# A change to a kernel

A Trainium2 kernel in Tile for eight cores. Each change is traced through the code before it is run; then its result is given, and at the end why.

## The inputs

From the reference program:

~~~python
kernel_name = 'mk_sandwich_d1_jaxref_r2_2a031b'
~~~

The reference program's inputs, by name, type and shape, before any split over the cores:

~~~text
L0_attn_x: bfloat16 [4, 2048, 512]
L0_attn_Wq: bfloat16 [512, 512]
L0_attn_bq: bfloat16 [512]
L0_attn_Wk: bfloat16 [512, 512]
L0_attn_bk: bfloat16 [512]
L0_attn_Wv: bfloat16 [512, 512]
L0_attn_bv: bfloat16 [512]
L0_attn_Wo: bfloat16 [512, 512]
L0_attn_bo: bfloat16 [512]
L0_ffn_weight: bfloat16 [512, 512]
L0_ffn_bias: bfloat16 [512]
L0_ffn_so_conv_w: bfloat16 [128, 4]
L0_ffn_so_conv_b: bfloat16 [128]
L0_ffn_so_gamma: bfloat16 [128]
L0_ffn_so_beta: bfloat16 [128]
L0_ffn_so_lin_w: bfloat16 [512, 128]
L0_ffn_so_lin_b: bfloat16 [512]
L0_ffn_si_conv_w: bfloat16 [128, 4]
L0_ffn_si_conv_b: bfloat16 [128]
L0_ffn_si_gamma: bfloat16 [128]
L0_ffn_si_beta: bfloat16 [128]
L0_ffn_si_lin_w: bfloat16 [512, 128]
L0_ffn_si_lin_b: bfloat16 [512]
~~~

## The kernel

This version passes the check below.

~~~python
from contextlib import ExitStack
import ml_dtypes
import numpy as np
from concourse import bass, mybir
from concourse.libnrt import ArmIdentity
from concourse.kernels.custom_comms.operand import get_peer_info
F32 = mybir.dt.float32
BF = mybir.dt.bfloat16
ACT = mybir.ActivationFunctionType
ALU = mybir.AluOpType
AX = mybir.AxisListType
POOL = mybir.EngineType.Pool
GROUP = [list(range(8))]
D = 512
EPS = 1e-5
NT = 8
_PHYS = {ArmIdentity(k, n=128).logical: ArmIdentity(k, n=128) for k in range(128)}
def route(arm, rank):
    peer = _PHYS[arm.logical - arm.logical % 8 + rank]
    return get_peer_info(arm.pa, peer.pa)
def input_shard_spec():
    return {"L0_attn_x": (("core_a", "core_b"), None, None)}
def kernel(tc, ins, outs):
    nc = tc.nc
    out = outs[0]
    bf16 = ml_dtypes.bfloat16
    pid = nc.sync.partition_id()
    half = pid % 2
    ident_np = np.eye(128, dtype=np.float32)
    tri = np.where(np.arange(128)[None, :] > np.arange(128)[:, None], -100.0, 0.0)
    masks_np = np.zeros((2, 128, 256), np.float32)
    masks_np[:, :, :128] = tri
    masks_np[0, :, 128:] = -100.0
    sel_np = (np.arange(32)[None, :] == (np.arange(128)[:, None] // 4)).astype(np.float32)
    const_np = np.concatenate([ident_np, 100.0 * ident_np, sel_np], axis=1).astype(bf16)
    const_d = nc.inline_tensor(const_np)
    masks_d = nc.inline_tensor(masks_np.astype(bf16))
    with ExitStack() as st:
        cp = st.enter_context(tc.tile_pool(name="const", bufs=1))
        ps = st.enter_context(tc.psum_pool(name="ps", bufs=1))
        wk = st.enter_context(tc.tile_pool(name="wk", bufs=2))
        dp = st.enter_context(tc.tile_pool(name="dp", bufs=1, space=bass.MemoryType.DRAM))
        def pe_bank(tag, bufs, dt=F32):
            return ps.tile([128, 512 if dt == F32 else 1024], dt, tag=tag, bufs=bufs, name=tag)
        E = lambda: pe_bank("e", 4)
        A = lambda: pe_bank("acc", 2)
        TP = lambda: pe_bank("tp", 2, BF)
        xin = ins["L0_attn_x"]
        xv = xin[0].rearrange("(i two p) d -> p i two d", two=2, p=128)
        xall = cp.tile([128, NT, D], BF, name="xall")
        for i, n in ((0, 1), (1, 1), (2, 2), (4, 2), (6, 2)):
            sl = slice(i, i + n)
            nc.sync.dma_start(out=xall[:, sl, :].unsqueeze(2), in_=xv[:, sl, bass.ds(half, 1), :])
        const = cp.tile([128, 288], BF, name="constt")
        nc.scalar.dma_start(out=const[:], in_=const_d[:])
        ident = const[:, 0:128]
        ident100 = const[:, 128:256]
        sel = const[:, 256:288]
        def wload(eng, name):
            t = cp.tile([128, 4, D], BF, tag=name, name=name)
            eng.dma_start(out=t[:], in_=ins[name].rearrange("(c p) d -> p c d", p=128))
            return t
        wk_t = wload(nc.scalar, "L0_attn_Wk")
        biases = cp.tile([128, 12], BF, name="biases")
        for i, n in enumerate(("bk", "bv", "bq")):
            nc.sync.dma_start(
                out=biases[:, 4 * i : 4 * i + 4], in_=ins[f"L0_attn_{n}"].rearrange("(c p) -> p c", p=128),
                allow_slow_non_contiguous=True,
            )
        wv_t = wload(nc.sync, "L0_attn_Wv")
        wo_t = wload(nc.sync, "L0_attn_Wo")
        bo_bc = cp.tile([128, D], BF, name="bo_bc")
        nc.sync.dma_start(out=bo_bc[:], in_=ins["L0_attn_bo"][:].partition_broadcast(128))
        wq_t = wload(nc.sync, "L0_attn_Wq")
        mask = cp.tile([128, 256], BF, name="mask")
        nc.sync.dma_start(out=mask[:], in_=masks_d[bass.ds(half, 1), :, :].rearrange("a p k -> (a p) k"))
        mhalf = cp.tile([128, 16], F32, name="mhalf")
        nc.gpsimd.memset(mhalf[:], -0.5)
        def rstd_of(mv, n):
            r = wk.tile([128, n], F32, tag=f"rstd{n}", bufs=4, name="rstd")
            nc.vector.tensor_scalar(r[:], mv[:, :, 1], EPS, None, ALU.add)
            nc.gpsimd.tensor_tensor(r[:], r[:], mhalf[:, 0:n], ALU.pow)
            return r
        def moments(src):
            bs = wk.tile([128, 6], F32, tag="bs", bufs=4, name="bs")
            mv = wk.tile([128, 1, 2], F32, tag="mv1", bufs=4, name="mv1")
            nc.vector.bn_stats(bs[:], src)
            nc.vector.bn_aggr(mv[:, 0, :], bs[:])
            return mv
        kO = [cp.tile([128, 4, 512], BF, name=f"kO{g}") for g in range(2)]
        kX = [cp.tile([128, 4, 512], BF, name=f"kX{g}") for g in range(2)]
        vO = [cp.tile([128, 4, D], BF, name=f"vO{g}") for g in range(2)]
        vX = [cp.tile([128, 4, D], BF, name=f"vX{g}") for g in range(2)]
        qT = [cp.tile([128, 4, 512], BF, name=f"qT{g}") for g in range(2)]
        xnT = [cp.tile([128, 4, 512], BF, tag=f"xnT{g}", name=f"xnT{g}") for g in range(2)]
        gath = [dp.tile([8, 128, D], BF, name=f"gath{j}") for j in range(NT)]
        stats = cp.tile([128, 8, 36], F32, name="stats")
        cc = st.enter_context(
            tc.collective(
                replica_groups=GROUP, sems=5 + NT,
                shared_outs=[t[:] for t in (*kX, *vX, stats, *gath)],
            )
        )
        def proj(wt, g, dst, bias, scl):
            for m in range(4):
                p = E()
                for c in range(4):
                    nc.tensor.matmul(p[:], wt[:, c, m * 128 : (m + 1) * 128], xnT[g][:, c, :], start=c == 0, stop=c == 3)
                nc.scalar.activation(dst[:, m, :], p[:], ACT.Relu, bias=bias[:, m : m + 1], scale=scl)
        def value(g, vT):
            for t in range(4):
                p = A()
                for c in range(4):
                    nc.tensor.matmul(p[:], vT[:, c, t * 128 : (t + 1) * 128], wo_t[:, c, :], start=c == 0, stop=c == 3)
                nc.vector.tensor_tensor(vO[g][:, t, :], p[:], bo_bc[:], ALU.add)
        def send(sem, dst, src):
            for arm in tc.SwitchCoreId([POOL], n=128):
                to = route(arm, (arm.logical % 8) ^ 1)
                cc.remote_dma(
                    dst[:], src[:], remote_sem=sem, pid=to.peer_pid, routing_id=to.peer_routing_id,
                    dma_engine_mask=to.peer_dma_mask,
                )
        for s in range(NT):
            mv = moments(xall[:, s, :])
            r = rstd_of(mv, 1)
            xn = wk.tile([128, D], BF, tag="xn", bufs=4, name="xn")
            nc.vector.tensor_scalar(xn[:], xall[:, s, :], mv[:, 0, 0:1], r[:], ALU.subtract, ALU.mult)
            tp = TP()
            for c in range(4):
                nc.tensor.transpose(tp[:, c * 128 : (c + 1) * 128], xn[:, c * 128 : (c + 1) * 128], ident)
            nc.scalar.copy(
                xnT[s // 4][:, :, (s % 4) * 128 : (s % 4 + 1) * 128], tp[:, 0:512].rearrange("p (c n) -> p c n", c=4)
            )
            if s == 3:
                bias_f = cp.tile([128, 12], F32, name="bias_f")
                scale = 1.0 / float(np.sqrt(np.float32(D)))
                nc.gpsimd.tensor_copy(bias_f[:, 0:8], biases[:, 0:8])
                nc.gpsimd.tensor_scalar(bias_f[:, 8:12], biases[:, 8:12], scale, None, ALU.mult)
        bk, bv, bqs = bias_f[:, 0:4], bias_f[:, 4:8], bias_f[:, 8:12]
        x1 = cp.tile([128, NT, D], F32, name="x1")
        x2 = cp.tile([128, NT, D], BF, name="x2")
        full = cp.tile([128, NT, D], BF, name="full")
        stat = cp.tile([128, 2, 18], F32, name="stat")
        pts = {}
        def banks_of(j):
            n0, n1 = min(j + 1, 4), max(j - 3, 0)
            lo = [(0, 0, n0), (1, 0, n0)]
            hi = [(0, 1, n1), (1, 1, n1)]
            out_ = [lo] if n0 <= 2 else [[lo[0]], [lo[1]]]
            if n1:
                out_ += [hi] if n1 <= 2 else [[hi[0]], [hi[1]]]
            return out_
        def scores(j):
            plan = banks_of(j)
            pm = wk.tile([128, 4], F32, tag="pm", bufs=3, name="pm")
            banks = []
            for b, parts in enumerate(plan):
                e = E()
                w = 0
                for ox, g, n in parts:
                    kt = (kX if ox else kO)[g]
                    diag = 4 * g + n - 1 == j
                    for c in range(4):
                        nc.tensor.matmul(
                            e[:, w : w + n * 128], qT[j // 4][:, c, (j % 4) * 128 : (j % 4 + 1) * 128], kt[:, c, 0 : n * 128],
                            start=c == 0, stop=c == 3 and not diag,
                        )
                    w += n * 128
                    if diag:
                        nc.tensor.matmul(e[:, w - 128 : w], ident100, mask[:, ox * 128 : ox * 128 + 128], start=False, stop=True)
                nc.vector.tensor_reduce(pm[:, b : b + 1], e[:, 0:w], AX.X, ALU.max)
                banks.append((e, w))
            nb = len(plan)
            nm = wk.tile([128, 1], F32, tag="nm", bufs=3, name="nm")
            nc.vector.tensor_reduce(nm[:], pm[:, 0:nb], AX.X, ALU.max, negate=True)
            pr = wk.tile([128, 2048], BF, tag="pr", bufs=2, name="pr")
            sm = wk.tile([128, 4], F32, tag="sm", bufs=3, name="sm")
            w0 = 0
            for b, (e, w) in enumerate(banks):
                nc.scalar.activation(pr[:, w0 : w0 + w], e[:, 0:w], ACT.Exp, bias=nm[:], scale=1.0, accum_out=sm[:, b : b + 1])
                w0 += w
            rs = wk.tile([128, 1], F32, tag="rs", bufs=3, name="rs")
            nc.vector.tensor_reduce(rs[:], sm[:, 0:nb], AX.X, ALU.add)
            nc.vector.reciprocal(rs[:], rs[:])
            pts[j] = (pr, rs)
        def attend(j):
            pr, rs = pts.pop(j)
            blocks = [(ox, g, t) for parts in banks_of(j) for ox, g, n in parts for t in range(n)]
            nblk = len(blocks)
            pT = wk.tile([128, 16, 128], BF, tag="pT", bufs=2, name="pT")
            for b0 in range(0, nblk, 8):
                n = min(8, nblk - b0)
                tp = TP()
                for i in range(n):
                    nc.tensor.transpose(tp[:, i * 128 : (i + 1) * 128], pr[:, (b0 + i) * 128 : (b0 + i + 1) * 128], ident)
                src = tp[:, 0 : n * 128].rearrange("p (n k) -> p n k", k=128)
                nc.vector.tensor_copy(pT[:, b0 : b0 + n, :], src)
            y = A()
            for b, (ox, g, t) in enumerate(blocks):
                nc.tensor.matmul(y[:], pT[:, b, :], (vX if ox else vO)[g][:, t, :], start=b == 0, stop=b == nblk - 1)
            o = wk.tile([128, D], F32, tag="o", bufs=2, name="o")
            nc.scalar.activation(o[:], y[:], ACT.Relu, scale=rs[:])
            mv = moments(o[:])
            r = rstd_of(mv, 1)
            nc.vector.tensor_scalar(o[:], o[:], mv[:, 0, 0:1], r[:], ALU.subtract, ALU.mult)
            (nc.vector if j == NT - 1 else nc.gpsimd).tensor_tensor(x1[:, j, :], o[:], xall[:, j, :], ALU.add)
            mv2 = moments(x1[:, j, :])
            r2 = rstd_of(mv2, 1)
            nc.vector.tensor_scalar(x2[:, j, :], x1[:, j, :], mv2[:, 0, 0:1], r2[:], ALU.subtract, ALU.mult)
        def turn(j):
            tp = TP()
            for c in range(4):
                nc.tensor.transpose(tp[:, c * 128 : (c + 1) * 128], x2[:, j, c * 128 : (c + 1) * 128], ident)
            nc.scalar.copy(x2T[j // 4][:, :, (j % 4) * 128 : (j % 4 + 1) * 128], tp[:, 0:512].rearrange("p (c n) -> p c n", c=4))
        def conv(k, j0, j1):
            n = (j1 - j0) * 128
            at = (j0 % 4) * 128
            for b in range(2):
                p = A()
                for c in range(4):
                    nc.tensor.matmul(p[:, 0:n], band[b][:, c, :], x2T[j0 // 4][:, c, at : at + n], start=c == 0, stop=c == 3)
                nc.vector.bn_stats(stat[:, b, k * 6 : k * 6 + 6], p[:, 0:n])
                nc.scalar.copy(xc[b][:, j0 * 128 : j1 * 128], p[:, 0:n])
        def dense(j):
            p = A()
            for c in range(4):
                nc.tensor.matmul(p[:], x2T[j // 4][:, c, (j % 4) * 128 : (j % 4 + 1) * 128], w_t[:, c, :], start=c == 0, stop=c == 3)
            nc.scalar.copy(full[:, j, :], p[:])
        vT = [wk.tile([128, 4, 512], BF, tag="vT", bufs=1, name="vT") for g in range(1)]
        proj(wk_t, 0, kO[0], bk, 1.0)
        proj(wv_t, 0, vT[0], bv, 1.0)
        send(cc.sems[0], kX[0], kO[0])
        value(0, vT[0])
        proj(wq_t, 0, qT[0], bqs, scale)
        send(cc.sems[1], vX[0], vO[0])
        w_t = wload(nc.sync, "L0_ffn_weight")
        rows = cp.tile([1, 3, D], BF, name="rows")
        for i, n in enumerate(["L0_ffn_so_lin_b", "L0_ffn_si_lin_b", "L0_ffn_bias"]):
            nc.sync.dma_start(out=rows[:, i, :], in_=ins[n][:].unsqueeze(0))
        ones = cp.tile([1, 128], BF, name="ones")
        nc.vector.memset(ones[:], 1.0)
        small = cp.tile([128, 2, 6], BF, name="small")
        small_f = cp.tile([128, 2, 6], F32, name="small_f")
        lws = cp.tile([128, 2, 4, 128], BF, name="lws")
        band = [cp.tile([128, 4, 128], BF, name=f"band{b}") for b in range(2)]
        linT = [cp.tile([128, D], BF, name=f"linT{b}") for b in range(2)]
        for i, b in enumerate(("so", "si")):
            for at, n, name in (
                (0, 4, ins[f"L0_ffn_{b}_conv_w"].rearrange("g f -> (g f)").rearrange("(c p) -> p c", p=128)),
                (4, 1, ins[f"L0_ffn_{b}_gamma"].rearrange("(c p) -> p c", p=128)),
                (5, 1, ins[f"L0_ffn_{b}_beta"].rearrange("(c p) -> p c", p=128)),
            ):
                nc.sync.dma_start(out=small[:, i, at : at + n], in_=name, allow_slow_non_contiguous=True)
            nc.sync.dma_start(out=lws[:, i], in_=ins[f"L0_ffn_{b}_lin_w"].rearrange("(c p) g -> p c g", p=128))
        def ffn_weights():
            nc.gpsimd.tensor_copy(small_f[:], small[:])
            for i in range(2):
                nc.gpsimd.memset(band[i][:], 0.0)
                for c in range(4):
                    nc.gpsimd.tensor_scalar(band[i][:, c, 32 * c : 32 * c + 32], sel, small_f[:, i, c : c + 1], None, ALU.mult)
                tp = TP()
                for c in range(4):
                    nc.tensor.transpose(tp[:, c * 128 : (c + 1) * 128], lws[:, i, c, :], ident)
                nc.scalar.copy(linT[i][:], tp[:, 0:512])
        proj(wk_t, 1, kO[1], bk, 1.0)
        cc.wait_inc(cc.sems[0], 16, acquire=[kX[0][:]])
        cc.wait_inc(cc.sems[1], 16, acquire=[vX[0][:]])
        scores(0)
        vT1 = wk.tile([128, 4, 512], BF, tag="vT", bufs=1, name="vT1")
        proj(wv_t, 1, vT1, bv, 1.0)
        send(cc.sems[2], kX[1], kO[1])
        scores(1)
        attend(0)
        value(1, vT1)
        send(cc.sems[3], vX[1], vO[1])
        scores(2)
        attend(1)
        proj(wq_t, 1, qT[1], bqs, scale)
        x2T = [cp.tile([128, 4, 512], BF, tag=f"xnT{g}", name=f"x2T{g}") for g in range(2)]
        xc = [cp.tile([128, 1024], F32, tag=("L0_attn_Wv", "L0_attn_Wq")[b], name=f"xc{b}") for b in range(2)]
        scores(3)
        attend(2)
        cc.wait_inc(cc.sems[2], 16, acquire=[kX[1][:]])
        cc.wait_inc(cc.sems[3], 16, acquire=[vX[1][:]])
        ffn_weights()
        turn(0)
        scores(4)
        dense(0)
        attend(3)
        turn(1)
        for j in range(4, NT):
            if j + 1 < NT:
                scores(j + 1)
            if j > 4:
                turn(j - 2)
            else:
                turn(2)
            dense(j - 3)
            if j == 5:
                conv(0, 0, 4)
            attend(j)
        turn(6)
        conv(1, 4, 7)
        for j in range(5, 7):
            dense(j)
        turn(7)
        conv(2, 7, 8)
        inc = cc.remote_dma_broadcast_einops(
            stats[:], stat[:].rearrange("p b s -> p (b s)"), remote_sem=cc.sems[4], repeat="R p f -> S p R f"
        )
        cc.wait_inc(cc.sems[4], inc, acquire=[stats[:]])
        dense(7)
        warm = wk.tile([128, 1], F32, tag="warm", bufs=1, name="warm")
        nc.scalar.activation(warm[:], mhalf[:, 0:1], ACT.Gelu)
        mvs = wk.tile([128, 2, 2], F32, tag="mvs", bufs=1, name="mvs")
        for b in range(2):
            flat = wk.tile([128, 144], F32, tag="flat", name="flat")
            nc.vector.tensor_copy(flat[:].rearrange("p (r s) -> p r s", s=18), stats[:, :, b * 18 : b * 18 + 18])
            nc.vector.bn_aggr(mvs[:, b, :], flat[:])
        r = rstd_of(mvs, 2)
        sc = wk.tile([128, 2], F32, tag="sc", bufs=1, name="sc")
        bi = wk.tile([128, 2], F32, tag="bi", bufs=1, name="bi")
        nc.vector.tensor_tensor(sc[:], r[:], small_f[:, :, 4], ALU.mult)
        nc.vector.tensor_tensor(bi[:], mvs[:, :, 0], sc[:], ALU.mult)
        nc.vector.tensor_tensor(bi[:], small_f[:, :, 5], bi[:], ALU.subtract)
        xaT = [cp.tile([128, 1024], BF, name=f"xa{b}") for b in range(2)]
        for hf in range(2):
            cols = slice(hf * 512, (hf + 1) * 512)
            for b in range(2):
                nc.scalar.activation(xaT[b][:, cols], xc[b][:, cols], ACT.Gelu, bias=bi[:, b : b + 1], scale=sc[:, b : b + 1])
        outv = out.rearrange("b (j r) d -> j b (r d)", r=256)
        is0 = pid == 0
        units = {}
        def begin(u):
            j, b = u // 2, u % 2
            lp = E()
            nc.tensor.matmul(lp[:], xaT[b][:, j * 128 : (j + 1) * 128], linT[b][:], start=True, stop=False)
            nc.tensor.matmul(lp[:], ones[:], rows[:, b, :], start=False, stop=True)
            m8 = wk.tile([128, 8], F32, tag="m8", bufs=8, name="m8")
            nc.vector.max(m8[:], lp[:])
            nm = wk.tile([128, 1], F32, tag="fnm", bufs=3, name="fnm")
            nc.vector.tensor_scalar(nm[:], m8[:, 0:1], -1.0, None, ALU.mult)
            e8 = wk.tile([128, 8], F32, tag="m8", bufs=8, name="e8")
            nc.scalar.activation(e8[:], m8[:], ACT.Exp, bias=nm[:])
            e = wk.tile([128, D], F32, tag="ex", bufs=5, name="ex")
            sm = wk.tile([128, 1], F32, tag="fsm", bufs=5, name="fsm")
            nc.scalar.activation(e[:], lp[:], ACT.Exp, bias=nm[:], accum_out=sm[:])
            exg = wk.tile([128, D], BF, tag="exg", bufs=5, name="exg")
            eng, by = (nc.gpsimd, x2) if b else (nc.vector, full)
            eng.tensor_tensor(exg[:], e[:], by[:, j, :], ALU.mult)
            units[u] = [e, sm, exg, e, e8]
        def knock(u, on_dve):
            unit = units[u]
            left, top = unit[3:]
            e1 = wk.tile([128, D], F32, tag="left", bufs=5, name="left")
            if on_dve:
                nc.vector.match_replace(e1[:], top[:], left[:], -1.0)
            else:
                sg = wk.tile([128, D], BF, tag="sg", bufs=4, name="sg")
                nc.scalar.activation(sg[:], left[:], ACT.Sign, bias=top[:, 7:8], scale=-1.0)
                nc.gpsimd.tensor_tensor(e1[:], left[:], sg[:], ALU.mult)
            m8 = wk.tile([128, 8], F32, tag="m8", bufs=8, name="m8")
            nc.vector.max(m8[:], e1[:])
            unit[3:] = e1, m8
        def close(u):
            e, sm, exg, _, top = units[u]
            gk = wk.tile([128, D], BF, tag="gk", bufs=4, name="gk")
            nc.vector.scalar_tensor_tensor(gk[:], e[:], top[:, 7:8], exg[:], ALU.is_ge, ALU.mult)
            rc = wk.tile([128, 1], F32, tag="rc", bufs=3, name="rc")
            nc.vector.reciprocal(rc[:], sm[:])
            dg = wk.tile([128, 128], BF, tag="dg", bufs=4, name="dg")
            nc.scalar.activation(dg[:], ident, ACT.Copy, scale=rc[:])
            units[u] = gk, dg
        def finish(j):
            (go, dgo), (gi, dgi) = units.pop(2 * j), units.pop(2 * j + 1)
            tp = pe_bank("tp", 2)
            for c in range(4):
                nc.tensor.matmul(tp[:, c * 128 : (c + 1) * 128], gi[:, c * 128 : (c + 1) * 128], dgi[:], start=True, stop=True)
            xsT = wk.tile([128, D], BF, tag="xsT", bufs=2, name="xsT")
            nc.scalar.copy(xsT[:], tp[:])
            o = A()
            nc.tensor.matmul(o[:], ones[:], rows[:, 2, :], start=True, stop=False)
            nc.tensor.matmul(o[:], dgo[:], go[:], start=False, stop=False)
            for c in range(4):
                nc.tensor.matmul(o[:], xsT[:, c * 128 : (c + 1) * 128], w_t[:, c, :], start=False, stop=c == 3)
            mv = moments(o[:])
            r = rstd_of(mv, 1)
            nb = wk.tile([128, 1], F32, tag="nb", bufs=3, name="nb")
            nc.vector.scalar_tensor_tensor(nb[:], mv[:, 0, 0:1], -1.0, r[:], ALU.mult, ALU.mult)
            y = wk.tile([128, D], F32, tag="o", bufs=2, name="y")
            nc.scalar.activation(y[:], o[:], ACT.Identity, bias=nb[:], scale=r[:])
            ob = wk.tile([128, D], BF, tag="ob", bufs=3, name="ob")
            last = j == NT - 1
            (nc.vector if last else nc.gpsimd).tensor_tensor(ob[:], y[:], x1[:, j, :], ALU.add)
            gv = gath[j][:].rearrange("(b h) p d -> b (h p d)", h=2)
            if not last:
                inc = cc.remote_dma_broadcast_einops(
                    gath[j][:], ob[:], remote_sem=cc.sems[5 + j], repeat="R p f -> S R p f"
                )
                cc.wait_inc(cc.sems[5 + j], inc, acquire=[gath[j][:]])
                nc.sync.dma_start(out=outv[j], in_=gv, cond=is0)
                return
            nc.sync.dma_start(out=outv[j, 0, 0 : 128 * D].rearrange("(p d) -> p d", d=D), in_=ob[:])
            for arm in tc.SwitchCoreId([POOL], n=128):
                rank = arm.logical % 8
                if rank:
                    to = route(arm, 0)
                    cc.remote_dma(
                        gath[j][rank], ob[:], remote_sem=cc.sems[5 + j], pid=to.peer_pid, routing_id=to.peer_routing_id,
                        dma_engine_mask=to.peer_dma_mask,
                    )
                else:
                    n = sum(
                        bin(get_peer_info(_PHYS[arm.logical + r].pa, arm.pa).peer_dma_mask).count("1") for r in range(1, 8)
                    )
                    cc.wait_inc(cc.sems[5 + j], n, acquire=[gath[j][:]])
            nc.sync.dma_start(out=outv[j, 1:4], in_=gv[1:4], cond=is0)
            nc.sync.dma_start(out=outv[j, 0:1, 128 * D :], in_=gv[0:1, 128 * D :], cond=is0)
        nu = 2 * NT
        for t in range(nu + 5):
            if t - 5 >= 0 and (t - 5) % 2:
                finish((t - 5) // 2)
            if 0 <= t - 3 < nu:
                knock(t - 3, False)
                close(t - 3)
            if 0 <= t - 2 < nu:
                knock(t - 2, False)
            if 0 <= t - 1 < nu:
                knock(t - 1, (t - 1) % 2 == 1)
            if t < nu:
                begin(t)
~~~

## The check

Each version is built for the chip and then run in the instruction-level simulator with its race detector on. The run must end, and the outputs must be finite and agree with the reference within bounds. A version can fail by a data race, a semaphore race, a deadlock, NaN or inf, wrong values, a read of memory that it has not written, or a refusal by the build. The simulator fills memory that was never written with NaN and refuses most reads of bytes that still belong to an earlier tile. Tile gives a tile its slot at its first write; tiles of one tag take their slots in the order in which the code first writes them, while other ready work may be reordered; a deadlock over slots is found when the kernel is built.

## Change 1, to the kernel above

~~~diff
--- before.py
+++ after.py
@@ -13,6 +13,9 @@
 GROUP = [list(range(8))]
 D = 512
 EPS = 1e-5
+STEEP = 2.0**60
+NUDGE = 2.0**-23
+DEPTH = -(2.0**50)
 NT = 8
 _PHYS = {ArmIdentity(k, n=128).logical: ArmIdentity(k, n=128) for k in range(128)}
 def route(arm, rank):
@@ -32,7 +35,7 @@
     masks_np[:, :, :128] = tri
     masks_np[0, :, 128:] = -100.0
     sel_np = (np.arange(32)[None, :] == (np.arange(128)[:, None] // 4)).astype(np.float32)
-    const_np = np.concatenate([ident_np, 100.0 * ident_np, sel_np], axis=1).astype(bf16)
+    const_np = np.concatenate([ident_np, 100.0 * ident_np, DEPTH * ident_np, sel_np], axis=1).astype(bf16)
     const_d = nc.inline_tensor(const_np)
     masks_d = nc.inline_tensor(masks_np.astype(bf16))
     with ExitStack() as st:
@@ -51,11 +54,12 @@
         for i, n in ((0, 1), (1, 1), (2, 2), (4, 2), (6, 2)):
             sl = slice(i, i + n)
             nc.sync.dma_start(out=xall[:, sl, :].unsqueeze(2), in_=xv[:, sl, bass.ds(half, 1), :])
-        const = cp.tile([128, 288], BF, name="constt")
+        const = cp.tile([128, 416], BF, name="constt")
         nc.scalar.dma_start(out=const[:], in_=const_d[:])
         ident = const[:, 0:128]
         ident100 = const[:, 128:256]
-        sel = const[:, 256:288]
+        deep = const[:, 256:384]
+        sel = const[:, 384:416]
         def wload(eng, name):
             t = cp.tile([128, 4, D], BF, tag=name, name=name)
             eng.dma_start(out=t[:], in_=ins[name].rearrange("(c p) d -> p c d", p=128))
@@ -120,7 +124,7 @@
                     dst[:], src[:], remote_sem=sem, pid=to.peer_pid, routing_id=to.peer_routing_id,
                     dma_engine_mask=to.peer_dma_mask,
                 )
-        for s in range(NT):
+        def normalize(s):
             mv = moments(xall[:, s, :])
             r = rstd_of(mv, 1)
             xn = wk.tile([128, D], BF, tag="xn", bufs=4, name="xn")
@@ -131,11 +135,15 @@
             nc.scalar.copy(
                 xnT[s // 4][:, :, (s % 4) * 128 : (s % 4 + 1) * 128], tp[:, 0:512].rearrange("p (c n) -> p c n", c=4)
             )
-            if s == 3:
-                bias_f = cp.tile([128, 12], F32, name="bias_f")
-                scale = 1.0 / float(np.sqrt(np.float32(D)))
-                nc.gpsimd.tensor_copy(bias_f[:, 0:8], biases[:, 0:8])
-                nc.gpsimd.tensor_scalar(bias_f[:, 8:12], biases[:, 8:12], scale, None, ALU.mult)
+        with tc.high_priority():
+            for s in range(4):
+                normalize(s)
+        bias_f = cp.tile([128, 12], F32, name="bias_f")
+        scale = 1.0 / float(np.sqrt(np.float32(D)))
+        nc.gpsimd.tensor_copy(bias_f[:, 0:8], biases[:, 0:8])
+        nc.gpsimd.tensor_scalar(bias_f[:, 8:12], biases[:, 8:12], scale, None, ALU.mult)
+        for s in range(4, NT):
+            normalize(s)
         bk, bv, bqs = bias_f[:, 0:4], bias_f[:, 4:8], bias_f[:, 8:12]
         x1 = cp.tile([128, NT, D], F32, name="x1")
         x2 = cp.tile([128, NT, D], BF, name="x2")
@@ -285,7 +293,6 @@
         ffn_weights()
         turn(0)
         scores(4)
-        dense(0)
         attend(3)
         turn(1)
         for j in range(4, NT):
@@ -295,21 +302,19 @@
                 turn(j - 2)
             else:
                 turn(2)
-            dense(j - 3)
             if j == 5:
                 conv(0, 0, 4)
             attend(j)
         turn(6)
         conv(1, 4, 7)
-        for j in range(5, 7):
-            dense(j)
         turn(7)
         conv(2, 7, 8)
         inc = cc.remote_dma_broadcast_einops(
             stats[:], stat[:].rearrange("p b s -> p (b s)"), remote_sem=cc.sems[4], repeat="R p f -> S p R f"
         )
         cc.wait_inc(cc.sems[4], inc, acquire=[stats[:]])
-        dense(7)
+        for j in range(4):
+            dense(j)
         warm = wk.tile([128, 1], F32, tag="warm", bufs=1, name="warm")
         nc.scalar.activation(warm[:], mhalf[:, 0:1], ACT.Gelu)
         mvs = wk.tile([128, 2, 2], F32, tag="mvs", bufs=1, name="mvs")
@@ -330,7 +335,7 @@
                 nc.scalar.activation(xaT[b][:, cols], xc[b][:, cols], ACT.Gelu, bias=bi[:, b : b + 1], scale=sc[:, b : b + 1])
         outv = out.rearrange("b (j r) d -> j b (r d)", r=256)
         is0 = pid == 0
-        units = {}
+        units, outs_of, obs = {}, {}, {}
         def begin(u):
             j, b = u // 2, u % 2
             lp = E()
@@ -338,37 +343,56 @@
             nc.tensor.matmul(lp[:], ones[:], rows[:, b, :], start=False, stop=True)
             m8 = wk.tile([128, 8], F32, tag="m8", bufs=8, name="m8")
             nc.vector.max(m8[:], lp[:])
-            nm = wk.tile([128, 1], F32, tag="fnm", bufs=3, name="fnm")
+            nm = wk.tile([128, 1], F32, tag="fnm", bufs=6, name="fnm")
             nc.vector.tensor_scalar(nm[:], m8[:, 0:1], -1.0, None, ALU.mult)
-            e8 = wk.tile([128, 8], F32, tag="m8", bufs=8, name="e8")
-            nc.scalar.activation(e8[:], m8[:], ACT.Exp, bias=nm[:])
-            e = wk.tile([128, D], F32, tag="ex", bufs=5, name="ex")
-            sm = wk.tile([128, 1], F32, tag="fsm", bufs=5, name="fsm")
+            e = wk.tile([128, D], F32, tag="ex", bufs=6, name="ex")
+            sm = wk.tile([128, 1], F32, tag="fsm", bufs=6, name="fsm")
             nc.scalar.activation(e[:], lp[:], ACT.Exp, bias=nm[:], accum_out=sm[:])
+            units[u] = [lp, m8, nm, e, sm]
+            mark(u)
+        def mark(u):
+            lp, m8 = units[u][0:2]
+            cut = wk.tile([128, 2], F32, tag="cut", bufs=6, name="cut")
+            nc.gpsimd.tensor_scalar(cut[:, 0:1], m8[:, 7:8], -STEEP * (1.0 - NUDGE), None, ALU.mult)
+            nc.gpsimd.tensor_scalar(cut[:, 1:2], m8[:, 7:8], -STEEP * (1.0 + NUDGE), cut[:, 0:1], ALU.mult, ALU.max)
+            sg = wk.tile([128, D], BF, tag="sg", bufs=4, name="sg")
+            nc.scalar.activation(sg[:], lp[:], ACT.Relu, bias=cut[:, 1:2], scale=STEEP)
+            units[u].append(sg)
+        def knock(u):
+            unit = units[u]
+            j, b = u // 2, u % 2
+            sg = unit.pop()
+            left = pe_bank("tp", 2)
+            nc.tensor.matmul(left[:], xaT[b][:, j * 128 : (j + 1) * 128], linT[b][:], start=True, stop=False)
+            nc.tensor.matmul(left[:], ones[:], rows[:, b, :], start=False, stop=False)
+            nc.tensor.matmul(left[:], deep, sg[:], start=False, stop=True)
+            m8 = wk.tile([128, 8], F32, tag="m8", bufs=8, name="m8")
+            nc.vector.max(m8[:], left[:])
+            unit[1] = m8
+        def strip(u):
+            _, m8, nm, e, _ = units[u][0:5]
+            top = wk.tile([128, 1], F32, tag="top", bufs=4, name="top")
+            nc.scalar.activation(top[:], m8[:, 7:8], ACT.Exp, bias=nm[:])
+            sg = wk.tile([128, D], BF, tag="sg", bufs=4, name="sg")
+            nc.scalar.activation(sg[:], e[:], ACT.Sign, bias=top[:], scale=-1.0)
+            rest = wk.tile([128, D], F32, tag="rest", bufs=3, name="rest")
+            nc.gpsimd.tensor_tensor(rest[:], e[:], sg[:], ALU.mult)
+            units[u].append(rest)
+        def gate(u):
+            _, _, _, e, _ = units[u][:5]
+            j, b = u // 2, u % 2
             exg = wk.tile([128, D], BF, tag="exg", bufs=5, name="exg")
-            eng, by = (nc.gpsimd, x2) if b else (nc.vector, full)
-            eng.tensor_tensor(exg[:], e[:], by[:, j, :], ALU.mult)
-            units[u] = [e, sm, exg, e, e8]
-        def knock(u, on_dve):
-            unit = units[u]
-            left, top = unit[3:]
-            e1 = wk.tile([128, D], F32, tag="left", bufs=5, name="left")
-            if on_dve:
-                nc.vector.match_replace(e1[:], top[:], left[:], -1.0)
-            else:
-                sg = wk.tile([128, D], BF, tag="sg", bufs=4, name="sg")
-                nc.scalar.activation(sg[:], left[:], ACT.Sign, bias=top[:, 7:8], scale=-1.0)
-                nc.gpsimd.tensor_tensor(e1[:], left[:], sg[:], ALU.mult)
+            nc.gpsimd.tensor_tensor(exg[:], e[:], (x2 if b else full)[:, j, :], ALU.mult)
+            units[u].append(exg)
+        def close(u):
+            _, _, _, e, sm, rest, exg = units[u]
             m8 = wk.tile([128, 8], F32, tag="m8", bufs=8, name="m8")
-            nc.vector.max(m8[:], e1[:])
-            unit[3:] = e1, m8
-        def close(u):
-            e, sm, exg, _, top = units[u]
-            gk = wk.tile([128, D], BF, tag="gk", bufs=4, name="gk")
-            nc.vector.scalar_tensor_tensor(gk[:], e[:], top[:, 7:8], exg[:], ALU.is_ge, ALU.mult)
+            nc.vector.max(m8[:], rest[:])
+            gk = wk.tile([128, D], BF, tag="gk", bufs=5, name="gk")
+            nc.vector.scalar_tensor_tensor(gk[:], e[:], m8[:, 7:8], exg[:], ALU.is_ge, ALU.mult)
             rc = wk.tile([128, 1], F32, tag="rc", bufs=3, name="rc")
             nc.vector.reciprocal(rc[:], sm[:])
-            dg = wk.tile([128, 128], BF, tag="dg", bufs=4, name="dg")
+            dg = wk.tile([128, 128], BF, tag="dg", bufs=5, name="dg")
             nc.scalar.activation(dg[:], ident, ACT.Copy, scale=rc[:])
             units[u] = gk, dg
         def finish(j):
@@ -379,37 +403,44 @@
             xsT = wk.tile([128, D], BF, tag="xsT", bufs=2, name="xsT")
             nc.scalar.copy(xsT[:], tp[:])
             o = A()
+            outs_of[j] = o
             nc.tensor.matmul(o[:], ones[:], rows[:, 2, :], start=True, stop=False)
             nc.tensor.matmul(o[:], dgo[:], go[:], start=False, stop=False)
             for c in range(4):
                 nc.tensor.matmul(o[:], xsT[:, c * 128 : (c + 1) * 128], w_t[:, c, :], start=False, stop=c == 3)
+        def norm(j):
+            o = outs_of.pop(j)
             mv = moments(o[:])
             r = rstd_of(mv, 1)
             nb = wk.tile([128, 1], F32, tag="nb", bufs=3, name="nb")
             nc.vector.scalar_tensor_tensor(nb[:], mv[:, 0, 0:1], -1.0, r[:], ALU.mult, ALU.mult)
             y = wk.tile([128, D], F32, tag="o", bufs=2, name="y")
             nc.scalar.activation(y[:], o[:], ACT.Identity, bias=nb[:], scale=r[:])
-            ob = wk.tile([128, D], BF, tag="ob", bufs=3, name="ob")
+            ob = wk.tile([128, D], BF, tag="ob", bufs=4, name="ob")
             last = j == NT - 1
             (nc.vector if last else nc.gpsimd).tensor_tensor(ob[:], y[:], x1[:, j, :], ALU.add)
-            gv = gath[j][:].rearrange("(b h) p d -> b (h p d)", h=2)
-            if not last:
-                inc = cc.remote_dma_broadcast_einops(
-                    gath[j][:], ob[:], remote_sem=cc.sems[5 + j], repeat="R p f -> S R p f"
-                )
-                cc.wait_inc(cc.sems[5 + j], inc, acquire=[gath[j][:]])
-                nc.sync.dma_start(out=outv[j], in_=gv, cond=is0)
-                return
-            nc.sync.dma_start(out=outv[j, 0, 0 : 128 * D].rearrange("(p d) -> p d", d=D), in_=ob[:])
+            obs[j] = ob
+            if j < NT - 2:
+                cc.remote_dma_broadcast_einops(gath[j][:], ob[:], remote_sem=cc.sems[5 + j], repeat="R p f -> S R p f")
+            else:
+                nc.sync.dma_start(out=outv[j, 0, 0 : 128 * D].rearrange("(p d) -> p d", d=D), in_=ob[:])
+        def ship(j):
             for arm in tc.SwitchCoreId([POOL], n=128):
                 rank = arm.logical % 8
                 if rank:
                     to = route(arm, 0)
                     cc.remote_dma(
-                        gath[j][rank], ob[:], remote_sem=cc.sems[5 + j], pid=to.peer_pid, routing_id=to.peer_routing_id,
-                        dma_engine_mask=to.peer_dma_mask,
+                        gath[j][rank], obs[j][:], remote_sem=cc.sems[5 + j], pid=to.peer_pid,
+                        routing_id=to.peer_routing_id, dma_engine_mask=to.peer_dma_mask,
                     )
-                else:
+        def deliver(j):
+            gv = gath[j][:].rearrange("(b h) p d -> b (h p d)", h=2)
+            if j < NT - 2:
+                cc.wait_inc(cc.sems[5 + j], 16, acquire=[gath[j][:]])
+                nc.sync.dma_start(out=outv[j], in_=gv, cond=is0)
+                return
+            for arm in tc.SwitchCoreId([POOL], n=128):
+                if arm.logical % 8 == 0:
                     n = sum(
                         bin(get_peer_info(_PHYS[arm.logical + r].pa, arm.pa).peer_dma_mask).count("1") for r in range(1, 8)
                     )
@@ -417,15 +448,29 @@
             nc.sync.dma_start(out=outv[j, 1:4], in_=gv[1:4], cond=is0)
             nc.sync.dma_start(out=outv[j, 0:1, 128 * D :], in_=gv[0:1, 128 * D :], cond=is0)
         nu = 2 * NT
-        for t in range(nu + 5):
-            if t - 5 >= 0 and (t - 5) % 2:
-                finish((t - 5) // 2)
+        for t in range(nu + 6):
             if 0 <= t - 3 < nu:
-                knock(t - 3, False)
                 close(t - 3)
             if 0 <= t - 2 < nu:
-                knock(t - 2, False)
+                knock(t - 2)
+                strip(t - 2)
+                gate(t - 2)
             if 0 <= t - 1 < nu:
-                knock(t - 1, (t - 1) % 2 == 1)
+                knock(t - 1)
+                mark(t - 1)
             if t < nu:
                 begin(t)
+                if t % 2 and t // 2 + 4 < NT:
+                    dense(t // 2 + 4)
+            if t % 2 == 0 and 0 <= t // 2 - 2 < NT:
+                finish(t // 2 - 2)
+            if t % 2 and 0 <= t // 2 - 2 < NT:
+                norm(t // 2 - 2)
+            if t % 2 and 0 <= t // 2 - 4 < NT - 2:
+                deliver(t // 2 - 4)
+        for j in range(NT - 4, NT - 2):
+            deliver(j)
+        for j in range(NT - 2, NT):
+            ship(j)
+        for j in range(NT - 2, NT):
+            deliver(j)
~~~

### Trace

1. Hunks in order.
- Constants STEEP = 2^60, NUDGE = 2^-23 and DEPTH = -2^50 are added.
- `const_np` and tile `const` grow from 288 to 416 columns; `deep` takes 256:384 and `sel` moves to 384:416.
- The loop over `s` becomes `normalize(s)`, the first four under `tc.high_priority()`; `bias_f` is made between the two halves.
- The `dense` calls move: 0 to 3 go after the `stats` wait, 4 to 7 into the final loop (tag `acc`).
- `begin`, `knock` and `close` are rewritten with `mark`, `strip` and `gate` (tags m8, fnm, ex, fsm, cut, sg, top, rest, exg, gk, dg; PSUM tags e and tp).
- `finish` splits into `finish`, `norm`, `ship` and `deliver` (semaphores 5 to 12, `gath`, `ob`, `outv`).
- The final loop runs to `nu + 6`, with a tail of deliver and ship calls.

2. Constants. The concatenated widths are 128 + 128 + 128 + 32 = 416, equal to the tile. 2^50 is a power of two, so bf16 holds it exactly. `sel` at 384:416 is the last block, which matches the host order.

3. Normalisation. `bias_f` is written before the first `proj`, its first reader. `biases` is loaded earlier by `nc.sync.dma_start`. `normalize` reads only `xall`, `ident`, `mhalf` and its own tiles, and the order of `xn` and `tp` first writes stays 0 to 7. Nothing is read before it is written.

4. Moved `dense`. Rows `full[:, 0:4]` are written before the final loop. In the loop, t = 1, 3, 5, 7 write rows 4, 5, 6, 7. The first reader of row 4 is `gate(8)` at t = 10, after the write at t = 3. `w_t` and `x2T` keep their slots, since no later tile takes tags `L0_ffn_weight` or `xnT0`/`xnT1`. Tag `acc` has two slots: `dense` frees its bank after one ScalarE copy, and `finish` at an even t is read by `norm` at the next odd t. No cycle appears.

5. Is the arithmetic of `mark` sound? With t the eighth value, `cut[:, 1:2]` is the larger of -2^60·t·(1 ± 2^-23). For positive t the bias is -2^60·t·(1 - 2^-23); for negative t it is the other product. In both cases an element equal to t gives about 2^37·|t|, which is positive. An element a few ulp lower gives a negative number and Relu returns 0. The matmul with `deep` then subtracts 2^50·sg, at least near 2^87·|t| for a struck element. For a gap of 100 the product is about 2^117, under fp32's limit, so no infinity. Unstruck elements receive only zero products, and `left` repeats the two matmuls of `lp` in the same order.

6. Does the rank count survive? The old code made four maxima: e8 and three knocks. The new code takes ranks 1–8 in `begin`, 9–16 and 17–24 in two `knock` calls, and 25–32 in `close` from `rest`. `strip` uses Sign(top - e): larger elements turn to -e and the equal one to 0, below any remaining positive value. The threshold is still rank 32.

7. Operand legality. GpSimd touches `m8`, `cut`, `e`, `sg`, `x2` and `full`, all SBUF. `lp` and `left` are read only by ScalarE and VectorE. In `knock`, `deep` and `sg` are both bf16 with K = 128, N = 512, one bank. The three-matmul group has a single `start=True` in a bank of its own, which matches the Trainium skill's page "PSUM — Partial Sum Buffer".

8. Slots. Tag `sg` is allocated as strip(t-2), mark(t-1), mark(t), three per trip over four slots. At trip t+1, strip(t-1) reuses the slot of mark(t-1) from trip t-1, which knock read at trip t. The second mark reuses strip(t-2), already consumed by GpSimd. The new begin's mark reuses the second mark of trip t, which the first knock of trip t+1 reads. `e` lives from trip u to u+3, four of six slots. `lp` lives to trip u+1, two of four banks. `gk` and `dg`: unit 2j closes at 2j+3, unit 2j+1 at 2j+4, and `finish(j)` runs at 2j+4 after that close. No slot wait circles. Space changes by under 1 KiB: left loses 10 KiB, while ex, rest, ob, gk and the small tiles gain about as much.

9. Trips of the final loop, with nu = 16 and t from 0 to 21.
- `finish(j)` at t = 2j + 4: t = 4 to 18, j = 0 to 7.
- `norm(j)` at t = 2j + 5: t = 5 to 19, j = 0 to 7.
- `deliver`, `if t % 2 and 0 <= t // 2 - 4 < NT - 2`: t = 9 gives 0, t = 11 gives 1, 13 gives 2, 15 gives 3, 17 gives 4, 19 gives 5, and 21 gives 6, which is refused by `< 6`.

So all of 0 to 5 are delivered inside the loop.

10. What does the tail do then? `for j in range(NT - 4, NT - 2): deliver(j)` covers j = 4 and 5, so both are delivered a second time. Each call does `cc.wait_inc(cc.sems[5 + j], 16, acquire=[gath[j][:]])`, on `cc.sems[9]` and `cc.sems[10]`.

11. How many increments arrive? The only sender for j < 6 is the single `cc.remote_dma_broadcast_einops(...)` in `norm(j)`, called once per j on each core. In the earlier code one such broadcast was matched by one `wait_inc` of its returned `inc`. If that count is 16, sixteen arrive on each core and the first `deliver(4)` uses all of them. The helper's body is not printed; its name and one-to-one use with each semaphore point to a wait for 16 further increments. The second wait needs a total of 32, and no line sends the other 16. Every core stops there.

12. Is the literal 16 right? `inc` came from the builder, and its value is not printed. Sixteen engines over eight receivers, summed over eight senders, would give 16. This stays open, but another count would break the first wait too.

13. The rest of the tail. `ship` for 6 and 7 follows the stuck waits. `obs[6]` and `obs[7]` are the last two `ob` tiles, so their data is intact. Ranks 1 to 7 send once, and rank 0 waits once for the summed popcount. These calls would match if they were reached. The repeated output DMA would write the same bytes as before.

14. Weighing. The selection arithmetic, slots and dense order close. The duplicate delivery of 4 and 5 holds on every schedule: two waits on one semaphore against one broadcast. The forecast is a hang at the second wait on `cc.sems[9]`. The remaining doubt is whether `wait_inc` takes a fresh count on each call.

Verdict before the run: it deadlocks (chance of passing: 7 in 100).

### Result

The version deadlocked.

~~~text
concourse.bass_interp.DeadlockException: Deadlock detected!
 Core 1 deadlocked waiting for Sem97 (barrier_Pool_Activation_PE_DVE_SP_release), sem=0 is_ge 1 in instruction I-5983
 Core 1 deadlocked waiting for Sem97 (barrier_Pool_Activation_PE_DVE_SP_release), sem=0 is_ge 1 in instruction I-5981
~~~

## Trying a fix

Steps 10 and 11 found the fault. Core 1's waits on Sem97, at 0 of 1 in I-5983 and I-5981, are likely victims: a barrier's release cannot come while `cc.sems[9]` and `cc.sems[10]` are announced to 32 and get 16. Each needs one `deliver`.

~~~diff
--- before.py
+++ after.py
@@ -469,6 +469,4 @@
             if t % 2 and 0 <= t // 2 - 4 < NT - 2:
                 deliver(t // 2 - 4)
-        for j in range(NT - 4, NT - 2):
-            deliver(j)
         for j in range(NT - 2, NT):
             ship(j)
~~~

The loop still delivers 0 to 5 once each, at t = 9 to 19, after each broadcast, so semaphores 5 to 10 are announced at 16, which eight senders adding 2 supply. Groups 6 and 7 keep one ship and one deliver. What remains is what the deadlock hid: values from the new strike arithmetic, a race between the separated ship and deliver arms, or a Shared destination that would need 32. Slots and spans recount cleanly, so passing is likely. Chance of passing: 85 in 100.

The patched version passed the check.

The pass confirms that the second announcements were the fault and that 16 per broadcast suffices; the patched version was not run on a chip. The patch cures the fault: each of groups 0 to 5 keeps one broadcast, one `deliver` and one output DMA. It gives up only the repeated DMAs for 4 and 5. Bounding the loop's `deliver` at `NT - 4` and keeping the tail would be another place, untested.

## Why change 1 failed

The rule, from the settled facts of the tools: by default, as here, `cc.wait_inc` stops nothing where it stands. It adds to the count announced on its semaphore; this core's later accesses to the acquired buffer wait for that total, and so does the end of the kernel. Before the change each broadcast was paired with one `cc.wait_inc` of its own `inc` inside `finish`. A chip would wait for the missing 16 too (not run).

The trace in hindsight. Steps 9 to 11 decided it: the trip count, the repeated tail, one broadcast per j on each core. False steps: 4, "after the write at t = 3": row 4 is written at t = 1, since 1 // 2 + 4 = 4. Step 11, "Every core stops there", and step 14, "a hang at the second wait on `cc.sems[9]`": the call holds no engine; the dependent DMA on SP and the kernel's end wait. Step 13, "`ship` for 6 and 7 follows the stuck waits": those Pool sends are not held by that call.

Steps 11 and 12 rested on the unprinted helper; the settled facts give 2 from each of 8 senders, 16 in all, and the patched version passes with that literal. Step 14's doubt is settled: counts add.

To carry over. When deliveries are moved into a pipelined loop with a drain loop behind it, enumerate which j each covers, and match the announced counts per semaphore to the remote sends that feed it.
